# A change to a kernel

A Trainium2 kernel in raw Bass. Each change is traced through the code before it is run; then its result is given, and at the end why.

## The inputs

The reference program's inputs, by name, type and shape:

~~~text
x: float32 [4, 128, 512]
ctx_768: float32 [4, 2048, 384]
mask_BxS_bf1: bool [4, 128]
mask_BxS2_bf1: bool [4, 2048]
L0_xattn_Wq: float32 [512, 128]
L0_xattn_Wk: float32 [384, 128]
L0_xattn_Wv: float32 [384, 512]
L0_xattn_W_film_in: float32 [512, 1024]
L0_xattn_b_film_in: float32 [1024]
L0_xattn_W_film_out: float32 [512, 1024]
L0_xattn_b_film_out: float32 [1024]
L0_xattn_g_norm_in: float32 [512]
L0_xattn_b_norm_in: float32 [512]
L0_xattn_g_norm_out: float32 [512]
L0_xattn_b_norm_out: float32 [512]
L0_xattn_g_ffn: float32 [512]
L0_xattn_b_ffn: float32 [512]
L0_xattn_W1: float32 [512, 2048]
L0_xattn_b1: float32 [2048]
L0_xattn_W2: float32 [2048, 512]
L0_xattn_b2: float32 [512]
L0_xattn_log_dt: float32 [512]
L0_xattn_A_re: float32 [512, 64]
L0_xattn_A_im: float32 [512, 64]
L0_xattn_C_re: float32 [512, 64]
L0_xattn_C_im: float32 [512, 64]
L0_xattn_D_skip: float32 [512]
L0_xattn_mod_gate: float32 []
L0_attn_Wq: float32 [512, 512]
L0_attn_Wk: float32 [512, 512]
L0_attn_Wv: float32 [512, 512]
L0_attn_Wo: float32 [512, 512]
L0_ffn_gate_w: float32 [16, 512]
L0_ffn_w1: float32 [16, 512, 1024]
L0_ffn_w2: float32 [16, 1024, 512]
~~~

## The kernel

This version passes the check below. Parts that the changes do not touch are left out, as marked.

~~~python
import math
from contextlib import ExitStack
import numpy as np
import concourse.bass as bass
from concourse import mybir
P = 128
B, T, D = 4, 128, 512
G, DV = 2048, 384
XH, DH = 4, 32
TOPK = 32
NCH = 32
NST = 64
HID = 4 * D
NH = 16
E, F, CAP = 16, 1024, 80
KD = D // P
KV = DV // P
GC, GT = G // 512, G // P
NT = B * XH
LA, LB = 8, 16
SCALE = 1.0 / math.sqrt(DH)
EPS = 1e-5
MASKED = -1.0e30
TAKEN = -3.0e38
ROUND = float(1.5 * 2 ** 23)
TWO_PI = 6.283185
NSLOT = E * CAP
# ... lines 28 to 35 stand in the diff
VECS = ("b2", "g_out", "b_out")
QKV_BANK = (6, 7, 6, 7, 0, 1, 2, 3, 6, 7, 0, 1)
# ... lines 38 to 44 stand in the diff
    _at += _w
NCONST = _at
NEAR = CONST["fxa"][0]
def shape_constants():
    c = np.zeros((P, NCONST), np.float32)
    def put(name, a):
        at, w = CONST[name]
        c[:, at:at + w] = a
    s = np.arange(P)[:, None].astype(np.float64)
    f = np.arange(P)[None, :].astype(np.float64)
    ang = 2 * np.pi * s * f / (2 * P)
    nyq = (-1.0) ** np.arange(P)
    put("ident", np.eye(P))
    put("fxa", np.cos(ang))
    fxb = -np.sin(ang)
    put("fkb", fxb)
    fxb = fxb.copy(); fxb[:, 0] = nyq
    put("fxb", fxb)
    fkp = np.cos(ang); fkp[:, 0] = nyq
    put("fkp", fkp)
    w = np.where(np.arange(P) == 0, 1.0, 2.0)[:, None] / (2 * P)
    put("ga", w * np.cos(ang.T))
    gb = -w * np.sin(ang.T)
    gb[0, :] = nyq / (2 * P)
    put("gb", gb)
    q = np.arange(P)
    put("causal", np.where(q[None, :] > q[:, None], MASKED, 0.0))
# ... lines 72 to 78 stand in the diff
    put("sign", 2 * top - 1)
    put("mhalf", -0.5)
    put("one", 1.0)
    put("sel", (q[:, None] % B == np.arange(B)[None, :]).astype(float))
    put("spare", NSLOT + P * np.arange(2 * B)[None, :] + q[:, None])
    return c
def sums_until(i):
    return 3 * (i // XH) + max(i % XH, 1)
def build(nc, I, out, xrows, yrows, kdram):
    fp32, bf16, u32, u8 = mybir.dt.float32, mybir.dt.bfloat16, mybir.dt.uint32, mybir.dt.uint8
    ALU, ACT, AX = mybir.AluOpType, mybir.ActivationFunctionType, mybir.AxisListType
    ctx = ExitStack()
    with ctx:
# ... lines 92 to 97 left out
        S_ = Sems()
        X = sb("X", [P, B, D])
        XT = sb("XT", [P, B, D])
        TT = sb("TT", [P, KD, D])
# ... lines 102 to 137 left out
        PR = sb("PR", [P, B, E])
# ... lines 139 to 141 left out
        OH = sb("OH", [P, B, 2, E])
        PICK = sb("PICK", [P, B, E], bf16)
        TRIB = sb("TRIB", [P, P], bf16)
        RK = sb("RK", [P, B, E])
        RT = sb("RT", [P, B, E])
# ... lines 147 to 152 left out
        GWT = sb("GWT", [P, KD, E])
        SCU = sb("SCU", [P, B, 2], u32)
        SC2 = sb("SC2", [P, B, 2])
# ... lines 156 to 162 left out
        AR = sb("AR", [P, AR_W])
        def at(off, *shape):
            n = int(np.prod(shape))
            assert off + n <= AR_W
            v = AR[:, off:off + n]
            if len(shape) == 2:
                v = v.rearrange("p (a b) -> p a b", b=shape[1])
            elif len(shape) == 3:
                v = v.rearrange("p (a b c) -> p a b c", b=shape[1], c=shape[2])
            return v
# ... lines 173 to 176 left out
        W = [at(23552, G), X[:, :, :].rearrange("p b d -> p (b d)")]
        DS = TT[:, :, :].rearrange("p k d -> p (k d)")
# ... lines 179 to 181 left out
        SA = [at(31744 + 512 * n, D) for n in range(4)] + [CCT[:, n, :] for n in range(3)] \
            + [TT[:, n, :] for n in range(3)] + [at(31744 + 512 * n, D) for n in range(2)]
# ... lines 184 to 201 left out
        CTT, XL = at(15360, KD, B * T), at(17408, B, D)
# ... lines 203 to 212 left out
        ZRO = at(5632, D)
        XG = at(15872, NXC, D)
        XET = at(8192, KD, NSLOT + TAIL)
        EW = [at(0, 2, KD * F), at(29696, 2, KD * F), at(21504, 2, KD * F)]
        EW1 = [w.rearrange("p a (k n) -> p a k n", k=KD) for w in EW]
        EW2 = [w.rearrange("p a (k n) -> p a k n", k=F // P) for w in EW]
        GA = at(15872, B, 2, D)
        H, HTL = CCT[:, 0:2, :].rearrange("p a b -> p (a b)"), CCT[:, 2, :]
        HT = TT[:, 0:2, :].rearrange("p a (b c) -> p (a b) c", c=P)
        HTT = TT[:, 2, :].rearrange("p (a b) -> p a b", b=P)
# ... lines 223 to 228 stand in the diff
            o, w = CONST[name]
            return CST[0:rows, o:o + w]
        ident = c("ident")
        PS = ctx.enter_context(nc.psum_tensor("PS", [P, 8, 512], fp32))
        block = ctx.enter_context(nc.Block())
        class Chain:
            def __init__(self, eng, name):
                self.eng, self.sem, self.n = eng, S_[name], 0
            def __call__(self, ins):
                self.n += 1
# ... lines 239 to 241 left out
        def _(eng):
            def load(dst, src, sem):
                eng.dma_start(dst, src).then_inc(S_[sem], 16)
            ctxv = I["ctx"].rearrange("b (j p) d -> b p j d", p=P)
            cxtv = I["ctxT"].rearrange("b (j p) g -> b p j g", p=P)
            def load_ctxT(n):
                b, k = divmod(n, GC)
                load(CXT[n if n < 4 else n % 2], cxtv[b, :, :, k * 512:k * 512 + 512],
                     f"ld_cxt{n if n < 4 else n % 2}")
            def load_ctx(b):
                for k in range(GC):
                    load(CTX[:, 4 * k:4 * k + 4, :], ctxv[b, :, 4 * k:4 * k + 4, :], f"ld_ctx{k}")
            load(X[:, :, :], I["x"].rearrange("b t d -> t b d"), "ld_x")
            load(CST[:, 0:NEAR], I["consts"][:, 0:NEAR], "ld_c")
            load(WK[:, :, :], I["Wk"].rearrange("(k p) n -> p k n", p=P), "ld_wk")
            load_ctxT(0)
            load(WQ[:, :, :], I["Wq"].rearrange("(k p) n -> p k n", p=P), "ld_w")
            load_ctxT(1)
            load(MU8[:, :].rearrange("p g -> p g"),
# ... lines 261 to 266 left out
            for n, a in ((2, "C_re"), (3, "C_im")):
                for half in (0, NST):
                    load(ABC[half:half + NST, n, :], I[a], "ld_cf")
            load(CST[:, NEAR:NCONST], I["consts"][:, NEAR:NCONST], "ld_far")
            load(TM8[:, :], I["mask_x"], "ld_small")
            load(MG[:, :], I["mod_gate"].partition_broadcast(P), "ld_small")
            load(DSK[:, :], I["D_skip"], "ld_small")
            load(B1[:, :], I["b1"], "ld_small")
            load(GWT[:, :, :], I["gate_w"].rearrange("(k p) e -> p k e", p=P), "ld_small")
            load(GFF[:, :], I["g_ffn"], "ld_small")
            load(BFF[:, :], I["b_ffn"], "ld_small")
            eng.wait_ge(S_["zero"], 1)
            eng.dma_start(xrows[0:NSLOT, :].rearrange("(c p) d -> p c d", p=P),
                          ZRO.unsqueeze(1).broadcast_to([P, NXC, D])).then_inc(S_["st_zero"], 16)
# ... lines 281 to 295 left out
            for k in range(KD):
                load(WFI[k], I["W_film_in"][k * P:(k + 1) * P, :], "ld_wfi")
            load(G_IN, I["g_in"].partition_broadcast(P), "ld_vin")
            load(B_IN, I["b_in"].partition_broadcast(P), "ld_vin")
            eng.wait_ge(S_["s_ps"], GC * NPH)
            load(WV[:, :, :], I["Wv"].rearrange("(k p) n -> p k n", p=P), "ld_wv")
# ... lines 302 to 304 left out
            for v, a in ((BFI, "b_film_in"), (BFO, "b_film_out")):
                load(v.rearrange("p a b -> p (a b)"), I[a].partition_broadcast(P), "ld_bf")
            eng.wait_ge(S_["masked"], NT - 2)
            for k in range(2):
                load(WFO[k], I["W_film_out"][k * P:(k + 1) * P, :], "ld_wfo")
            eng.wait_ge(S_["masked"], NT)
            for k in range(2, KD):
                load(WFO[k], I["W_film_out"][k * P:(k + 1) * P, :], "ld_wfo")
            kv = kdram.rearrange("(g d) (a m) -> (d a) g m", d=16, m=LB)
            eng.wait_ge(S_["diag"], 4)
            eng.dma_start(kv, RD).then_inc(S_["st_k"], 16)
            eng.wait_ge(S_["st_k"], 16)
            load(KRAW, kdram.rearrange("(k p) l -> p k l", p=P), "ld_k")
            eng.wait_ge(S_["added"], 3 * B)
            load(X[:, :, :], I["x"].rearrange("b t d -> t b d"), "ld_x")
            eng.wait_ge(S_["cc_ps"], B)
            load(W1[:, :, :], I["W1"].rearrange("(k p) n -> p k n", p=P), "ld_w1")
            eng.wait_ge(S_["ct_ps"], KD + 1)
            for n in VECS:
                load(VEC[n], I[n].partition_broadcast(P), "ld_vec")
            eng.wait_ge(S_["x3"], B)
            load(W2[:, :, :], I["W2"].rearrange("(k p) n -> p k n", p=P), "ld_w2")
            eng.wait_ge(S_["f1_ps"], HID // P)
            for n, a in enumerate(("Aq", "Ak", "Av", "Ao")):
                load(WTR[:, n, :, :], I[a].rearrange("(k p) n -> p k n", p=P), f"ld_attn{n}")
            w1v = I["w1"].rearrange("e (k p) n -> e p k n", p=P)
            w2v = I["w2"].rearrange("e (k p) n -> e p k n", p=P)
            def load_half(s):
                for x in range(2):
                    if s in UP:
                        load(EW1[s % 3][:, x, :, :], w1v[2 * UP.index(s) + x], f"ld_e{s % 3}")
                    else:
                        load(EW2[s % 3][:, x, :, :], w2v[2 * DOWN.index(s) + x], f"ld_e{s % 3}")
            eng.wait_ge(S_["f2_ps"], B)
            load_half(0)
            eng.wait_ge(S_["av_ps"], 4)
            load_half(1)
            eng.wait_ge(S_["o_ps"], B)
# ... lines 343 to 350 stand in the diff
                else:
                    eng.wait_ge(S_["m2_ps"], DOWN.index(s - 3) + 1)
                load_half(s)
            for b in range(B):
                eng.wait_ge(S_["fin"], b + 1)
                eng.dma_start(out[b], X[:, b, :]).then_inc(S_["st_out"], 16)
            eng.wait_ge(S_["st_out"], 16 * B)
        @block.gpsimd
        def _(eng):
            link = Chain(eng, "pool_chain")
            def rstd(n, lo=0, hi=B):
                eng.wait_ge(S_["var"], n)
                eng.tensor_tensor(RS[:, lo:hi], VE[:, lo:hi], c("mhalf")[:, lo:hi], ALU.pow).then_inc(S_["rstd"], 1)
# ... lines 364 to 387 left out
            def magnitudes(q):
# ... lines 389 to 391 left out
                for lo, hi in ((0, NST), (NST, 0)):
                    eng.dma_start(PW[hi:hi + NST], PM[lo:lo + NST]).then_inc(S_["swap"], 16)
# ... lines 394 to 403 left out
            def gains(b):
                eng.wait_ge(S_["xn"], b + 1)
                link(eng.tensor_tensor(XL[:, b, :], XL[:, b, :], G_IN, ALU.mult))
                eng.tensor_tensor(XL[:, b, :], XL[:, b, :], B_IN, ALU.add).then_inc(S_["xlg"], 1)
            def ratios():
                are, aim, cr, ci = (ABC[:, n, :] for n in range(4))
                tt, ts = eng.tensor_tensor, eng.tensor_scalar
# ... lines 411 to 421 left out
            def coefficients():
                tt, ts = eng.tensor_tensor, eng.tensor_scalar
                mul, add, sub = ALU.mult, ALU.add, ALU.subtract
                eng.wait_ge(S_["s4"], 4)
                link(ts(SA[6], SA[5], 1.0, None, add))
                link(tt(SA[4], SA[6], SA[4], mul))
                link(tt(SA[2], SA[2], SA[2], mul))
                link(ts(SA[2], SA[2], -2.0, None, mul))
# ... lines 430 to 436 left out
                link(ts(A1, SA[2], c("sign"), 1.0, mul, mul))
# ... lines 438 to 444 left out
            eng.tensor_scalar(SELB[:, :], c("sel"), 1.0, None, ALU.mult).then_inc(S_["selb"], 1)
# ... lines 446 to 448 left out
            eng.tensor_tensor(RS2[:, :], VE2[:, :], c("mhalf"), ALU.pow).then_inc(S_["rstd"], 1)
# ... lines 450 to 468 left out
            eng.wait_ge(S_["gate"], 4)
# ... lines 470 to 472 left out
            eng.tensor_scalar(IDB[:, :], ident, 1.0, None, ALU.mult).then_inc(S_["maskb"], 1)
# ... lines 474 to 476 left out
                rstd(4 + b, b, b + 1)
            for b in range(B):
                rstd(8 + 2 * b, b, b + 1)
                rstd(9 + 2 * b, b, b + 1)
            for b in range(B):
                rstd(16 + b, b, b + 1)
            eng.wait_ge(S_["st_zero"], 16)
            eng.wait_ge(S_["slots"], 1)
            for b in range(B):
                for k in range(2):
# ... lines 487 to 493 stand in the diff
                for k in range(2):
                    eng.indirect_dma_start(GA[:, b, k, :], None, yrows, bass.IndirectOffsetOnAxis(
                        ap=SLU[:, b, k:k + 1], axis=0)).then_inc(S_[f"ld_g{b}"], 16)
        @block.scalar
        def _(eng):
            link = Chain(eng, "act_chain")
            def columns(b, bank, ps, done):
                eng.wait_ge(S_[ps], b + 1)
                eng.activation(TT[:, :, b * T:(b + 1) * T], PS[:, bank, :].rearrange("p (a b) -> p a b", b=T),
                               ACT.Copy).then_inc(S_[done], 1)
            def context_keys(b, chunks):
                for k in chunks:
# ... lines 506 to 509 left out
                    eng.activation(KT[b % 2][:, k * 512:(k + 1) * 512], PS[:, 4 + n % 2, :], ACT.Copy)\
                       .then_inc(S_["kt_sb"], 1)
            def scores(m, chunks):
                for k in chunks:
                    n = GC * m + k
                    eng.wait_ge(S_["s_ps"], n + 1)
                    for j in range(2):
# ... lines 517 to 519 left out
                        eng.activation(SC[i % NSC][:, k * 512:(k + 1) * 512], PS[:, 2 * (k % 2) + j, :], ACT.Copy)\
                           .then_inc(S_["s_sb"], 1)
            def exponentials(m):
                eng.wait_ge(S_["topk"], m + 1)
                pair = [(i, V32[:, i % 4, :], SM[:, i % 4, :]) for i in (2 * m, 2 * m + 1)]
                for i, v, a in pair:
                    link(eng.activation(a[:, 0:1], v[:, 0:1], ACT.Copy, scale=-SCALE))
# ... lines 527 to 537 left out
            def attended_rows(b, part):
                for k in part:
# ... lines 540 to 542 left out
                    eng.activation(AT[:, 4 * k:4 * k + 4, :], PS[:, 5 + k % 2, :]
                                   .rearrange("p (a b) -> p a b", b=P), ACT.Copy).then_inc(S_["at_sb"], 1)
            def attended(b):
                eng.wait_ge(S_["cc_ps"], b + 1)
                eng.activation(CC[:, :], PS[:, 6, 0:DV], ACT.Copy, scale=TM[:, b:b + 1]).then_inc(S_["cc_sb"], 1)
                eng.wait_ge(S_["cct_ps"], b + 1)
                eng.activation(CCT[:, :, b * T:(b + 1) * T], PS[:, 6, 0:DV].rearrange("p (a b) -> p a b", b=P),
                               ACT.Copy).then_inc(S_["cct_sb"], 1)
            def lag_turns(q):
# ... lines 552 to 554 left out
                for k in range(LA):
                    eng.activation(ZA[:, :, k], ut, ACT.Identity, bias=c("off1"), scale=float(LB * k))
            def step_turns(q):
                ut = UT[:, q * P:(q + 1) * P]
                for k in range(LB):
                    last = eng.activation(ZT[:, k, :], ut, ACT.Identity, bias=c("off1"), scale=float(k))
                last.then_inc(S_["turn"], 1)
            def powers(q):
# ... lines 563 to 566 left out
                eng.preload_act_table_set("natural_log_exp_and_others")
# ... lines 568 to 573 left out
            def text_columns(b, bank):
                eng.wait_ge(S_["tr_ps"], b + 1)
                eng.activation(TT[:, :, b * T:(b + 1) * T], PS[:, bank, :].rearrange("p (a b) -> p a b", b=T),
                               ACT.Copy).then_inc(S_["tr_sb"], 1)
# ... lines 578 to 588 left out
            eng.activation(QT[:, 0:T], PS[:, 6, 0:T], ACT.Copy).then_inc(S_["q_sb"], 1)
# ... lines 590 to 601 left out
            eng.preload_act_table_set("natural_log_exp_and_others")
            for m in range(NPH + 1):
# ... lines 604 to 606 left out
                if late:
# ... lines 608 to 617 left out
                    if q == 3:
# ... lines 619 to 621 left out
                        for b in range(B):
                            eng.activation(XL[:, b, :], XT[:, b, :], ACT.Identity, bias=NB2[:, b:b + 1],
                                           scale=RS2[:, b:b + 1]).then_inc(S_["xn"], 1)
                else:
# ... lines 626 to 632 left out
                    if m == 0:
# ... lines 634 to 636 left out
                        eng.activation(QT[:, T:B * T], PS[:, 6, T:B * T], ACT.Copy).then_inc(S_["q_sb"], 1)
                    if m == 2:
                        eng.wait_ge(S_["ld_small"], 16 * 7)
                        link(eng.activation(TM[:, :], TM8[:, :], ACT.Copy))
# ... lines 641 to 646 left out
            for k in range(KD):
                eng.wait_ge(S_["ct_ps"], k + 1)
                eng.activation(CTT[:, k, 0:3 * T], PS[:, k, 0:3 * T], ACT.Copy, scale=MG[:, 0:1])\
                   .then_inc(S_["ct_sb"], 1)
            eng.wait_ge(S_["ld_bf"], 32)
            for v in (BFI, BFO):
                eng.activation(v[:, 0, :], v[:, 0, :], ACT.Identity, bias=c("one"), scale=MG[:, 0:1])\
                   .then_inc(S_["gate"], 1)
                eng.activation(v[:, 1, :], v[:, 1, :], ACT.Copy, scale=MG[:, 0:1]).then_inc(S_["gate"], 1)
# ... lines 656 to 658 left out
            eng.activation(KTD[:, :], PS[:, 5, :], ACT.Copy).then_inc(S_["ktd"], 1)
            eng.wait_ge(S_["ct_ps"], KD + 1)
            eng.activation(CTT[:, :, 3 * T:B * T], PS[:, 0, :].rearrange("p (a b) -> p a b", b=T),
                           ACT.Copy, scale=MG[:, 0:1]).then_inc(S_["ct_sb"], 1)
            eng.wait_ge(S_["spec_ps"], 1)
            for dst, bank in ((KA, 4), (KP, 5), (KB, 7)):
                eng.activation(dst[:, :], PS[:, bank, :], ACT.Copy).then_inc(S_["spec"], 1)
            def ffn_columns(b):
                eng.wait_ge(S_["th_ps"], b + 1)
                for k in range(KD):
                    last = eng.activation(TT[:, k, b * T:(b + 1) * T], PS[:, 5, k * P:(k + 1) * P], ACT.Identity,
# ... lines 670 to 678 left out
            for b in range(3):
                columns(b, 4 + b % 2, "ta_ps", "ta_sb")
            for n in range(12):
                if n == 3:
                    columns(3, 5, "ta_ps", "ta_sb")
                eng.wait_ge(S_["qkv_ps"], n + 1)
                dst = VA[:, n, :] if n < 3 else QA[:, n - 3, :] if n < 7 else KS[:, n - 7, :] if n < 11 else VA[:, 3, :]
                eng.activation(dst, PS[:, QKV_BANK[n], :], ACT.Copy).then_inc(S_["qkv_sb"], 1)
            eng.preload_act_table_set("natural_log_exp_and_others")
            def row_reciprocals(u):
                eng.wait_ge(S_["av_ps"], u + 1)
# ... lines 690 to 693 left out
            for u in range(4):
                for j in range(4):
                    n = 4 * u + j
                    eng.wait_ge(S_["a_shift"], n + 1)
                    eng.activation(PB[:, j, :], PB[:, j, :], ACT.Exp, scale=SCALE).then_inc(S_["a_exp"], 1)
                if u:
                    row_reciprocals(u - 1)
                for j in range(4):
                    n = 4 * u + j
                    eng.wait_ge(S_["pt_ps"], n + 1)
                    if u and j == 0:
# ... lines 705 to 715 stand in the diff
                    eng.wait_ge(S_["ht_ps"], 3 * m)
                eng.activation(H[:, 0:512], PS[:, 4, :], ACT.Gelu).then_inc(S_["h_sb"], 1)
                eng.activation(H[:, 512:1024], PS[:, 5, :], ACT.Gelu).then_inc(S_["h_sb"], 1)
                eng.activation(HTL, PS[:, 6, :], ACT.Gelu).then_inc(S_["h_sb"], 1)
            pair_gelu(0)
            for m in range(NPAIR):
                if m + 1 < NPAIR:
                    pair_gelu(m + 1)
                y, yt, st = Y[m % 2], YT[m % 2], f"st_y{m % 2}"
                eng.wait_ge(S_["m2_ps"], m + 1)
                if m >= 2:
                    eng.wait_ge(S_[st], 16 * 6 * (m // 2))
                eng.activation(y, PS[:, m % 2, :], ACT.Copy).then_inc(S_["y_sb"], 1)
                eng.activation(yt, PS[:, 2, 0:256], ACT.Copy).then_inc(S_["y_sb"], 1)
                if m + 1 < NPAIR:
                    eng.wait_ge(S_["y_sb"], 2 * (m + 1))
                    for x in range(2):
                        r = (2 * m + x) * CAP
                        eng.dma_start(yrows[r:r + ROWS, :], y[ROWS * x:ROWS * x + ROWS, :]).then_inc(S_[st], 16)
                        for n in range(2):
                            q = ROWS * x + 32 * n
                            eng.dma_start(yrows[r + ROWS:r + CAP, 256 * n:256 * n + 256], yt[q:q + TAIL, :])\
                               .then_inc(S_[st], 16)
        @block.vector
        def _(eng):
# ... lines 741 to 749 left out
            def normal(src, b, n, gain=None, bias=None, done=None):
                eng.wait_ge(S_["rstd"], n)
                last = eng.tensor_scalar(XL[:, b, :], src[:, b, :], MV[:, b, 0:1], RS[:, b:b + 1],
                                         ALU.subtract, ALU.mult)
                if gain is not None:
                    link(last)
                    link(eng.tensor_tensor(XL[:, b, :], XL[:, b, :], gain, ALU.mult))
                    last = eng.tensor_tensor(XL[:, b, :], XL[:, b, :], bias, ALU.add)
                if done:
                    last.then_inc(S_[done], 1)
                else:
                    link(last)
            def exact(i):
# ... lines 763 to 769 left out
                exact_link(eng.tensor_scalar(XW, XW, TAKEN, None, ALU.is_equal))
# ... lines 771 to 795 left out
            def settle(m):
                for g in range(4):
                    last = eng.reduce_sum(FQ[:, g:g + 1], FL[32 * g:32 * g + 32, :], AX.X)
                link(last)
                link(eng.reduce_max(FT[:, 0:1], FQ[:, :], AX.X))
                link(eng.transpose(FTT[:, :], FT[:, :]))
                link(eng.reduce_max(FM[0:1, :], FTT[0:1, :], AX.X))
# ... lines 803 to 820 left out
            def diagonal(q):
                eng.wait_ge(S_["g_ps"], q + 1)
                m = c("diag").unsqueeze(1).broadcast_to([P, P, 4])
                link(eng.tensor_tensor(GD.rearrange("p (a b) -> p a b", b=4),
                                       PS[:, 7, :].rearrange("p (a b) -> p a b", b=4), m, ALU.mult))
                eng.reduce_sum(RD[:, GRPS * q:GRPS * (q + 1), :],
                               GD.rearrange("p (a b c) -> p a b c", b=LB, c=4), AX.X).then_inc(S_["diag"], 1)
            eng.wait_ge(S_["ld_x"], 16)
            first = stats(X, 0)
            count[0] += 1
            for b in range(1, B):
                link(eng.bn_stats(out=BN[:, b, :], in_=X[:, b, :]))
# ... lines 833 to 835 left out
            for b in range(B):
                eng.wait_ge(S_["rstd"], min(b, 1) + first)
                eng.tensor_scalar(XT[:, b, :], X[:, b, :], MV[:, b, 0:1], RS[:, b:b + 1],
# ... lines 839 to 849 left out
            tt, ts = eng.tensor_tensor, eng.tensor_scalar
            mul, add, sub = ALU.mult, ALU.add, ALU.subtract
            link(tt(UT, DTE[:, :], aim, mul))
            ts(UT, UT, 1.0 / (2 * math.pi), None, mul).then_inc(S_["ut"], 1)
            link(tt(AL, DTE[:, :], are, mul))
            eng.wait_ge(S_["ut"], 1)
            link(ts(SA[0], UT, 0.5, None, mul))
            link(ts(SA[1], SA[0], ROUND, -ROUND, add, add))
            link(tt(SA[2], SA[0], SA[1], sub))
            link(ts(SA[1], UT, ROUND, -ROUND, add, add))
# ... lines 860 to 863 left out
            link(ts(RDEN[:, :], RDEN[:, :], 0.5, None, mul))
# ... lines 865 to 885 left out
            def modulate(b):
                xl = XL[:, b, :]
# ... lines 888 to 890 left out
                link(tt(xl, xl, US, mul))
                link(tt(xl, PS[:, 1, :], xl, add))
                tt(xl, xl, BFI[:, 1, :], add).then_inc(S_["x2"], 1)
# ... lines 894 to 901 left out
            eng.wait_ge(S_["gate"], 4)
# ... lines 903 to 907 left out
            for b in range(B):
# ... lines 909 to 915 left out
                if b:
                    normal(XT, b - 1, 3 + b, done="xl")
# ... lines 918 to 928 left out
            normal(XT, 3, 7, done="xl")
# ... lines 930 to 932 left out
            for b in range(B):
# ... lines 934 to 936 left out
                normal(XT, b, stats(XT, b), VEC["g_out"], VEC["b_out"])
                link(tt(X[:, b, :], X[:, b, :], XL[:, b, :], add))
                normal(X, b, stats(X, b), done="xl")
            def shift(u):
                for j in range(4):
# ... lines 942 to 944 left out
                    link(eng.reduce_max(WM[:, j, :], s, AX.X))
                    if u:
                        eng.wait_ge(S_["pt_ps"], n - 3)
                    tt(PB[:, j, :].rearrange("p (a b) -> p a b", b=T), s,
                       WM[:, j, :].unsqueeze(2).broadcast_to([P, B, T]), sub).then_inc(S_["a_shift"], 1)
            shift(0)
            for u in range(4):
                if u + 1 < 4:
                    shift(u + 1)
                eng.wait_ge(S_["a_rec"], u + 1)
                tt(TT[:, u, :], PS[:, 6, :], ARC, mul).then_inc(S_["ao_sb"], 1)
                eng.wait_ge(S_["ao_sb"], u + 1)
            for b in range(B):
# ... lines 958 to 968 stand in the diff
            for k in range(2):
                link(tt(OH[:, :, k, :], c("expert").unsqueeze(1).broadcast_to([P, B, E]),
                        I8F[:, :, k:k + 1].broadcast_to([P, B, E]), ALU.is_equal))
            tt(PICK[:, :, :], OH[:, :, 0, :], OH[:, :, 1, :], add).then_inc(S_["pick"], 1)
            eng.wait_ge(S_["pick"], 1)
            eng.wait_ge(S_["rk_ps"], 1)
            link(eng.tensor_copy(RK[:, :, :], PS[:, 6, 0:B * E].rearrange("p (a b) -> p a b", b=E)))
            for k in range(2):
                link(tt(RT[:, :, :], RK[:, :, :], OH[:, :, k, :], mul))
                link(eng.reduce_sum(R2[:, :, k], RT[:, :, :], AX.X))
            link(ts(OKW[:, :, :], R2[:, :, :], float(CAP), None, ALU.is_lt))
            spare = c("spare").rearrange("p (a b) -> p a b", b=2)
            link(eng.scalar_tensor_tensor(out=SL[:, :, :], in0=I8F[:, :, :], scalar=float(CAP), in1=R2[:, :, :],
                                          op0=mul, op1=add))
            link(tt(SC2[:, :, :], SL[:, :, :], spare, sub))
# ... lines 984 to 989 stand in the diff
            link(tt(RT[:, :, :], RT[:, :, :], PICK[:, :, :], mul))
            link(ts(RT[:, :, :], RT[:, :, :], -1.0, None, add))
            link(tt(WS[:, :, 0], V8[:, :, 0], V8[:, :, 1], add))
            link(ts(WS[:, :, 0], WS[:, :, 0], 1e-6, None, add))
            link(eng.reciprocal(WS[:, :, 0], WS[:, :, 0]))
            link(tt(WT2[:, :, :], V8[:, :, 0:2], WS[:, :, 0:1].broadcast_to([P, B, 2]), mul))
            link(tt(WT2[:, :, :], WT2[:, :, :], OKW[:, :, :], mul))
            for x in range(2):
                link(ts(LW[:, :, :], I8F[:, :, :], float(E - 2 + x), None, ALU.is_equal))
                link(tt(LW[:, :, :], LW[:, :, :], WT2[:, :, :], mul))
                link(tt(LS[:, :, x], LW[:, :, 0], LW[:, :, 1], add))
                link(tt(WT2[:, :, :], WT2[:, :, :], LW[:, :, :], sub))
            link(eng.memset(OHT[0], 0.0))
            link(eng.memset(OHT[1], 0.0))
            for b in range(B):
                for x in range(2):
                    rank, w = RT[:, b, E - 2 + x:E - 1 + x], LS[:, b, x:x + 1]
                    link(ts(OHM[:, b, ROWS * x:ROWS * x + ROWS], c("slot")[:, 0:ROWS], rank, w, ALU.is_equal, mul))
                    for n in range(2):
                        q = ROWS * x + 32 * n
                        link(ts(OHT[n][:, b, q:q + TAIL], c("slot")[:, ROWS:CAP], rank, w, ALU.is_equal, mul))
# ... lines 1011 to 1021 stand in the diff
            for m in range(NPAIR):
                for n in range(XCH[m], XCH[m + 1]):
                    row_columns(n, GRP[m] + n - XCH[m])
                for j, dst in enumerate((HT[:, 0:4, :], HT[:, 4:8, :], HTT)):
                    g = GRP[m + 1] - 3 + j
                    eng.wait_ge(S_["ht_ps"], 3 * m + j + 1)
                    eng.tensor_copy(dst, PS[:, (3, 7)[g % 2], :].rearrange("p (a b) -> p a b", b=P))\
                       .then_inc(S_["tg_sb"], 1)
            for b in range(B):
                eng.wait_ge(S_[f"ld_g{b}"], 32)
                for k in range(2):
                    link(eng.scalar_tensor_tensor(out=X[:, b, :], in0=GA[:, b, k, :], scalar=WT2[:, b, k:k + 1],
                                                  in1=X[:, b, :], op0=mul, op1=add))
            for b in range(B):
                eng.wait_ge(S_["last_ps"], b + 1)
                tt(X[:, b, :], X[:, b, :], PS[:, (4, 5, 3, 7)[b], :], add).then_inc(S_["fin"], 1)
        @block.tensor
        def _(eng):
            mm = eng.matmul
            def tr(dst, src, rows=P, **kw):
                return eng.transpose(dst, src, c("ident", rows)[:, 0:rows])
# ... lines 1043 to 1047 left out
            def queries(lo, hi):
                eng.wait_ge(S_["tr_sb"], hi)
                for k in range(KD):
                    last = mm(PS[:, 6, lo * T:hi * T], WQ[:, k, :], TT[:, k, lo * T:hi * T],
                              start=k == 0, stop=k == KD - 1)
                last.then_inc(S_["q_ps"], 1)
            def columns(b, bank, xl, done):
                eng.wait_ge(S_["xl"], xl + b + 1)
                for k in range(KD):
                    last = tr(PS[:, bank, k * P:(k + 1) * P], XL[:, b, k * P:(k + 1) * P])
                last.then_inc(S_[done], 1)
            def context_keys(b, chunks):
                for k in chunks:
                    n = GC * b + k
                    slot = n if n < 4 else n % 2
                    eng.wait_ge(S_[f"ld_cxt{slot}"], 16 * (n // 2 if n >= 4 else 1) if slot < 2 else 16)
                    if n >= 2:
                        eng.wait_ge(S_["kt_sb"], n - 1)
                    for j in range(KV):
                        last = mm(PS[:, 4 + n % 2, :], WK[:, j, :], CXT[slot][:, j, :],
                                  start=j == 0, stop=j == KV - 1)
                    last.then_inc(S_["kt_ps"], 1)
            def scores(m, chunks):
# ... lines 1071 to 1073 left out
                for k in chunks:
# ... lines 1075 to 1078 left out
                    for j in range(2):
                        h = 2 * (m % 2) + j
                        r = slice(DH * h, DH * h + DH)
                        mm(PS[:, 2 * (k % 2) + j, :], QT[r, t], KT[b % 2][r, cols], start=True, stop=False)
                    for j in range(2):
                        h = 2 * (m % 2) + j
                        r = slice(DH * h, DH * h + B)
                        last = mm(PS[:, 2 * (k % 2) + j, :], SELB[r, b:b + 1].broadcast_to([B, P]), MROW[r, cols], start=False, stop=True)
# ... lines 1087 to 1098 left out
            def context_rows(b):
                eng.wait_ge(S_["at_sb"], 4 * (b + 1))
                for g in range(GT):
                    if g % 4 == 0:
                        eng.wait_ge(S_[f"ld_ctx{g // 4}"], 16 * (b + 1))
                    last = mm(PS[:, 6, 0:DV], AT[:, g, :], CTX[:, g, :], start=g == 0, stop=g == GT - 1)
# ... lines 1105 to 1110 left out
            def lags(q):
                eng.wait_ge(S_["powers"], q + 1)
                eng.wait_ge(S_["steps"], q + 1)
                if q:
                    eng.wait_ge(S_["diag"], q)
                for g in range(GRPS):
                    for j in range(4):
                        d = slice(16 * g + 4 * j, 16 * g + 4 * j + 4)
                        last = mm(PS[32 * j:32 * j + 32, 7, 64 * g:64 * g + 64],
# ... lines 1120 to 1163 left out
            def film(b, w, bank, sem):
                for j in range(2):
                    for k in range(KD):
                        last = mm(PS[:, bank + j, :], CTT[:, k, b * T:(b + 1) * T], w[k][:, j * D:(j + 1) * D],
# ... lines 1168 to 1177 left out
            def transform(b):
                eng.wait_ge(S_["x2"], b + 1)
                eng.wait_ge(S_["yf"], b)
                for n, m in enumerate(("fxa", "fxb")):
                    last = mm(PS[:, 2 + n, :], c(m), XL[:, b, :], start=True, stop=True)
                last.then_inc(S_["xf_ps"], 1)
            def inverse(b):
                eng.wait_ge(S_["yf"], b + 1)
                eng.wait_ge(S_["x3"], b)
                mm(PS[:, 4, :], c("ga"), U[0], start=True, stop=False)
                mm(PS[:, 4, :], c("gb"), U[2], start=False, stop=True).then_inc(S_["y_ps"], 1)
# ... lines 1189 to 1191 left out
            for k in range(KD):
                for j in range(KV):
                    last = mm(PS[:, k, 0:3 * T], WV[:, j, k * P:(k + 1) * P], CCT[:, j, 0:3 * T],
# ... lines 1195 to 1209 left out
            for k in range(KD):
                for j in range(KV):
                    last = mm(PS[:, 0, k * T:(k + 1) * T], WV[:, j, k * P:(k + 1) * P], CCT[:, j, 3 * T:B * T],
# ... lines 1213 to 1215 left out
            for m, bank in (("fxa", 4), ("fkp", 5), ("fkb", 7)):
                last = mm(PS[:, bank, :], c(m), KTD[:, :], start=True, stop=True)
# ... lines 1218 to 1223 left out
            for b in range(1, B):
# ... lines 1225 to 1231 left out
                columns(b - 1, 5, 0, "th_ps")
            def up(f, lo, hi):
                for k in range(KD):
                    last = mm(PS[:, f % 8, lo * T:hi * T], W1[:, k, f * P:(f + 1) * P], TT[:, k, lo * T:hi * T],
# ... lines 1236 to 1242 left out
            columns(3, 5, 0, "th_ps")
# ... lines 1244 to 1251 left out
            for b in range(B):
                for f in range(HID // P):
                    last = mm(PS[:, b, :], GEL[:, f, b * T:(b + 1) * T], W2[:, f, :], start=f == 0, stop=f == HID // P - 1)
                last.then_inc(S_["f2_ps"], 1)
                if b:
                    if b == 3:
                        eng.wait_ge(S_["ta_sb"], 1)
                    columns(b - 1, 4 + (b - 1) % 2, B, "ta_ps")
            def project(n):
                if n in QKV_LAST:
                    eng.wait_ge(S_["qkv_sb"], QKV_LAST[n] + 1)
                for k in range(KD):
                    if n < 3 or n == 11:
                        blk = slice(min(n, 3) * P, min(n, 3) * P + P)
                        last = mm(PS[:, QKV_BANK[n], :], TT[:, k, blk], WTR[:, 2, k, :], start=k == 0, stop=k == KD - 1)
                    else:
                        a, m = divmod(n - 3, 4)
                        last = mm(PS[:, QKV_BANK[n], :], WTR[:, a, k, m * P:(m + 1) * P], TT[:, k, :],
# ... lines 1270 to 1276 left out
            columns(3, 5, B, "ta_ps")
# ... lines 1278 to 1282 left out
            def block_scores(u):
                for j in range(4):
                    if u:
                        eng.wait_ge(S_["a_shift"], 4 * u - 3 + j)
                    mm(PS[:, j, :].rearrange("p (a b) -> p a b", b=T), IDB[:, :],
                       CMB[:, :].unsqueeze(1).broadcast_to([P, B, T]), start=True, stop=False)
                for b in range(B):
                    t = slice(b * T, (b + 1) * T)
                    for j in range(4):
                        r = slice(DH * j, DH * j + DH)
                        last = mm(PS[:, j, t], QA[r, u, t], KS[r, u, t], start=False, stop=b == B - 1)
# ... lines 1294 to 1304 left out
            def block_values(u):
# ... lines 1306 to 1308 left out
                for b in range(B):
                    t = slice(b * T, (b + 1) * T)
                    for j in range(4):
                        r, h = slice(DH * j, DH * j + DH), 4 * u + j
                        mm(PS[r, 6, t], VA[:, b, DH * h:DH * h + DH], PBT[:, j, t], start=True, stop=True)
                for j in range(4):
                    r = slice(DH * j, DH * j + DH)
                    last = mm(PS[r, 7, :], c("ones")[:, 0:DH], PBT[:, j, :], start=True, stop=True)
                last.then_inc(S_["av_ps"], 1)
            eng.wait_ge(S_["maskb"], 3)
            block_scores(0)
            for u in range(4):
                if u + 1 < 4:
                    block_scores(u + 1)
                block_transposes(u)
                block_values(u)
            eng.wait_ge(S_["ao_sb"], 4)
# ... lines 1326 to 1332 stand in the diff
            for b in range(B):
                for k in range(KD):
                    last = mm(PS[:, 4 + b, :], TT[:, k, b * T:(b + 1) * T], WTR[:, 3, k, :], start=k == 0, stop=k == KD - 1)
# ... lines 1336 to 1346 stand in the diff
                for j in range(b + 1):
                    last = mm(PS[:, 6, b * E:(b + 1) * E], TRIB[:, :] if j == b else ONEB[:, :], PICK[:, j, :],
                              start=j == 0, stop=j == b)
            last.then_inc(S_["rk_ps"], 1)
            def row_columns(n, g):
                eng.wait_ge(S_[f"ld_xg{n // 2}"], 16)
                if g >= 2:
                    eng.wait_ge(S_["tg_sb"], g - 1)
                for k in range(KD):
                    last = tr(PS[:, (3, 7)[g % 2], k * P:(k + 1) * P], XG[:, n, k * P:(k + 1) * P])
                last.then_inc(S_["xg_ps"], 1)
# ... lines 1358 to 1366 stand in the diff
                            x, at_ = q // 2, a + CAP * (q // 2) + 32 * (q % 2)
                            mm(PS[32 * q:32 * q + 32, 4 + j, :], XET[:, k, at_:at_ + 32],
                               w[:, x, k, 512 * j:512 * j + 512], start=k == 0, stop=k == KD - 1)
                for k in range(KD):
                    for q in range(4):
                        x, j, at_ = q // 2, q % 2, a + CAP * (q // 2) + ROWS
                        last = mm(PS[32 * q:32 * q + 32, 6, :], XET[:, k, at_:at_ + 32],
                                  w[:, x, k, 512 * j:512 * j + 512], start=k == 0, stop=k == KD - 1)
                last.then_inc(S_["m1_ps"], 1)
            def pair_down(m):
                w, s = EW2[DOWN[m] % 3], DOWN[m]
                eng.wait_ge(S_[f"ld_e{s % 3}"], 32 * (s // 3 + 1))
                eng.wait_ge(S_["tg_sb"], GRP[m + 1])
                if m:
                    eng.wait_ge(S_["y_sb"], 2 * m)
                for f in range(F // P):
                    for q in range(4):
                        mm(PS[32 * q:32 * q + 32, m % 2, :], HT[:, f, 32 * q:32 * q + 32], w[:, q // 2, f, :],
                           start=f == 0, stop=f == F // P - 1)
                for f in range(F // P):
                    for q in range(4):
                        x, n = q // 2, q % 2
                        at_ = ROWS * x + 32 * (f // 4)
# ... lines 1390 to 1404 stand in the diff
                eng.wait_ge(S_["h_sb"], 3 * (m + 1))
                for j in range(3):
                    g = GRP[m + 1] - 3 + j
                    eng.wait_ge(S_["tg_sb"], g - 1)
                    for f in range(4):
                        src = H[:, (4 * j + f) * P:(4 * j + f + 1) * P] if j < 2 else HTL[:, f * P:(f + 1) * P]
                        last = tr(PS[:, (3, 7)[g % 2], f * P:(f + 1) * P], src)
                    last.then_inc(S_["ht_ps"], 1)
                if m + 1 < NPAIR:
                    pair_up(m + 1)
                pair_down(m)
            eng.wait_ge(S_["y_sb"], 2 * NPAIR)
            for b in range(B):
                t, bank = slice(b * T, (b + 1) * T), (4, 5, 3, 7)[b]
                mm(PS[:, bank, :], OWM[:, t], Y[(NPAIR - 1) % 2], start=True, stop=False)
                mm(PS[:, bank, 0:256], OWT[0][:, t], YT[(NPAIR - 1) % 2], start=False, stop=False)
                mm(PS[:, bank, 256:512], OWT[1][:, t], YT[(NPAIR - 1) % 2], start=False, stop=True)\
# ... lines 1422 to 1432 left out
def kernel(**inputs):
# ... lines 1434 to 1458 left out
    yrows = nc.dram_tensor("expert_rows", (NSLOT - 2 * CAP, D), _mybir.dt.float32, kind="Internal").ap()
# ... lines 1460 to 1463 left out
~~~

## The check

Each version is built for the chip and then run in the instruction-level simulator with its race detector on. The run must end, and the outputs must be finite and agree with the reference within bounds. A version can fail by a data race, a semaphore race, a deadlock, NaN or inf, wrong values, a read of memory that it has not written, or a refusal by the build. The simulator fills memory that was never written with NaN and refuses most reads of bytes that still belong to an earlier tile.

## Change 1, to the kernel above

~~~diff
--- before.py
+++ after.py
@@ -28,8 +28,9 @@
 NROW = NSLOT + 2 * B * T
 NXC = NSLOT // P
 NPAIR, ROWS, TAIL = E // 2, 64, CAP - 64
-XCH = [min((2 * CAP * (m + 1) + TAIL - 1) // P + 1, NXC) for m in range(NPAIR)] + [NXC]
-GRP = [5 + 3 * m + XCH[m] - XCH[0] for m in range(NPAIR + 1)]
+FIRST = 2 * CAP + TAIL
+XCH = [1] + [min((2 * CAP * (m + 1) + TAIL - 1) // P + 1, NXC) for m in range(1, NPAIR)] + [NXC]
+GRP = [3 + 3 * m + XCH[m] - XCH[0] for m in range(NPAIR + 1)]
 UP = [max(2 * m - 1, 0) for m in range(NPAIR)]
 DOWN = [min(2 * m + 2, 2 * NPAIR - 1) for m in range(NPAIR)]
 NPH, NSC = NT // 2, 5
@@ -38,7 +39,7 @@
 QKV_LAST = {2: 0, 3: 1, 8: 2, 9: 3, 10: 4, 11: 5}
 CONST = {}
 _at = 0
-for _n, _w in [("ident", P), ("diag", 4), ("off1", 1), ("sign", 1), ("mhalf", 4), ("sel", B), ("one", 1), ("slot", CAP),
+for _n, _w in [("ident", P), ("diag", 4), ("off1", 1), ("sign", 1), ("mhalf", 4), ("sel", B), ("one", 1), ("slot", FIRST),
                ("expert", E), ("spare", 2 * B), ("fxa", P), ("fxb", P), ("fkp", P), ("fkb", P), ("ga", P), ("gb", P),
                ("causal", P), ("tri", P), ("ones", P)]:
     CONST[_n] = (_at, _w)
@@ -72,7 +73,7 @@
     put("tri", (q[:, None] < q[None, :]).astype(float))
     put("ones", 1.0)
     put("diag", (q[:, None] // LA % 4 == np.arange(4)[None, :]).astype(float))
-    put("slot", np.arange(CAP)[None, :])
+    put("slot", np.arange(FIRST)[None, :])
     put("expert", np.arange(E)[None, :])
     top = (q < NST).astype(float)[:, None]
     put("off1", 0.25 * top)
@@ -223,6 +224,7 @@
         YT = [TT[:, 3, 0:256], TT[:, 3, 256:512]]
         Y = [XT[:, 0, :], XT[:, 1, :]]
         OWM, OWT = XT[:, 2, :], [XT[:, 3, :], KA[:, :]]
+        OHF = at(13824, B, FIRST)
         OHM = KP[:, :].rearrange("p (a b) -> p a b", b=P)
         OHT = [v[:, :].rearrange("p (a b) -> p a b", b=P) for v in (KB, QT)]
         def c(name, rows=P):
@@ -343,8 +345,10 @@
             load_half(2)
             xgv = xrows[0:NSLOT, :].rearrange("(c p) d -> p c d", p=P)
             eng.wait_ge(S_["st_x"], 16 * 2 * B)
+            eng.wait_ge(S_["first_ps"], 2)
             for h in range(NXC // 2):
-                load(XG[:, 2 * h:2 * h + 2, :], xgv[:, 2 * h:2 * h + 2, :], f"ld_xg{h}")
+                lo = max(2 * h, 1)
+                load(XG[:, lo:2 * h + 2, :], xgv[:, lo:2 * h + 2, :], f"ld_xg{h}")
             for s in range(3, 2 * NPAIR):
                 if s - 3 in UP:
                     eng.wait_ge(S_["m1_ps"], UP.index(s - 3) + 1)
@@ -487,7 +491,7 @@
                     eng.indirect_dma_start(xrows, bass.IndirectOffsetOnAxis(ap=SCU[:, b, k:k + 1], axis=0),
                                            XL[:, b, :], None).then_inc(S_["st_x"], 16)
             eng.wait_ge(S_["gslots"], 1)
-            eng.wait_ge(S_["xg_ps"], NXC)
+            eng.wait_ge(S_["xg_ps"], NXC - 1)
             eng.wait_ge(S_["st_y0"], 16 * 6 * (NPAIR // 2))
             eng.wait_ge(S_["st_y1"], 16 * 6 * (NPAIR // 2 - 1))
             for b in range(B):
@@ -705,11 +709,18 @@
                         eng.wait_ge(S_["av_ps"], u)
                     eng.activation(PBT[:, j, :], PS[:, 4 + j % 2, :], ACT.Copy).then_inc(S_["pt_sb"], 1)
             row_reciprocals(3)
+            eng.preload_act_table_set("sigmoid_and_others")
             for b in range(B):
                 columns(b, b % 2, "tm_ps", "tm_sb")
             eng.wait_ge(S_["lg_ps"], 1)
-            eng.activation(PR[:, :, :], PS[:, 2, 0:B * E].rearrange("p (a b) -> p a b", b=E),
-                           ACT.Sigmoid).then_inc(S_["probs"], 1)
+            eng.activation(PR[:, 0:3, :], PS[:, 2, 0:3 * E].rearrange("p (a b) -> p a b", b=E), ACT.Sigmoid)\
+               .then_inc(S_["probs"], 1)
+            eng.wait_ge(S_["lg_ps"], 2)
+            eng.activation(PR[:, 3, :], PS[:, 3, 0:E], ACT.Sigmoid).then_inc(S_["probs"], 1)
+            for j in range(2):
+                eng.wait_ge(S_["first_ps"], j + 1)
+                eng.activation(XET[:, 2 * j:2 * j + 2, 0:FIRST], PS[:, j, 0:2 * FIRST]
+                               .rearrange("p (a b) -> p a b", b=FIRST), ACT.Copy).then_inc(S_["first_sb"], 1)
             def pair_gelu(m):
                 eng.wait_ge(S_["m1_ps"], m + 1)
                 if m:
@@ -958,11 +969,9 @@
                 eng.wait_ge(S_["o_ps"], b + 1)
                 link(tt(X[:, b, :], X[:, b, :], PS[:, 4 + b, :], add))
                 stats(X, b)
-                if b:
-                    normal(X, b - 1, 15 + b, done="xl")
-            normal(X, 3, 19, done="xl")
-            eng.wait_ge(S_["probs"], 1)
-            for b in range(B):
+                normal(X, b, 16 + b, done="xl")
+            for b in range(B):
+                eng.wait_ge(S_["probs"], 1 + b // 3)
                 link(eng.max(V8[:, b, :], PR[:, b, :]))
                 link(eng.max_index(I8[:, b, :], V8[:, b, :], PR[:, b, :]))
             link(eng.tensor_copy(I8F[:, :, :], I8[:, :, 0:2]))
@@ -984,6 +993,11 @@
             link(tt(SC2[:, :, :], SC2[:, :, :], OKW[:, :, :], mul))
             link(tt(SC2[:, :, :], SC2[:, :, :], spare, add))
             eng.tensor_copy(SCU[:, :, :], SC2[:, :, :]).then_inc(S_["slots"], 1)
+            eng.wait_ge(S_["av_ps"], 4)
+            for b in range(B):
+                link(ts(OHF[:, b, :], c("slot"), SC2[:, b, 0:1], None, ALU.is_equal))
+                eng.scalar_tensor_tensor(out=OHF[:, b, :], in0=c("slot"), scalar=SC2[:, b, 1:2], in1=OHF[:, b, :],
+                                         op0=ALU.is_equal, op1=add).then_inc(S_["ohf"], 1)
             link(ts(SL[:, :, :], SL[:, :, :], float(NSLOT - 2 * CAP - 1), None, ALU.min))
             eng.tensor_copy(SLU[:, :, :], SL[:, :, :]).then_inc(S_["gslots"], 1)
             link(ts(RT[:, :, :], RK[:, :, :], 1.0, None, add))
@@ -1011,11 +1025,10 @@
             link(eng.memset(XET[:, :, NSLOT:NSLOT + TAIL], 0.0))
             eng.memset(EV3[:, :], 0.0).then_inc(S_["ohl"], 1)
             def row_columns(n, g):
-                eng.wait_ge(S_["xg_ps"], n + 1)
-                eng.tensor_copy(XET[:, :, n * P:(n + 1) * P], PS[:, (3, 7)[g % 2], :]
-                                .rearrange("p (a b) -> p a b", b=P)).then_inc(S_["tg_sb"], 1)
-            for n in range(2):
-                row_columns(n, n)
+                lo = max(n * P, FIRST)
+                eng.wait_ge(S_["xg_ps"], n)
+                eng.tensor_copy(XET[:, :, lo:(n + 1) * P], PS[:, (3, 7)[g % 2], :]
+                                .rearrange("p (a b) -> p a b", b=P)[:, :, lo - n * P:P]).then_inc(S_["tg_sb"], 1)
             for n, dst in enumerate((OWM, OWT[0], OWT[1])):
                 eng.wait_ge(S_["ow_ps"], n + 1)
                 eng.tensor_copy(dst, PS[:, (3, 7)[n % 2], :]).then_inc(S_["tg_sb"], 1)
@@ -1326,7 +1339,7 @@
             def gate(b):
                 eng.wait_ge(S_["tm_sb"], b + 1)
                 for k in range(KD):
-                    last = mm(PS[:, 2, b * E:(b + 1) * E], TT[:, k, b * T:(b + 1) * T], GWT[:, k, :],
+                    last = mm(PS[:, 2 + b // 3, b % 3 * E:(b % 3 + 1) * E], TT[:, k, b * T:(b + 1) * T], GWT[:, k, :],
                               start=k == 0, stop=k == KD - 1)
                 return last
             eng.wait_ge(S_["ld_small"], 16 * 7)
@@ -1336,11 +1349,12 @@
                 last.then_inc(S_["o_ps"], 1)
                 if b >= 2:
                     columns(b - 2, b % 2, 2 * B, "tm_ps")
-            for b in range(2, B):
-                eng.wait_ge(S_["tm_sb"], b - 1)
-                columns(b, b % 2, 2 * B, "tm_ps")
-                gate(b - 2)
-            gate(2)
+            eng.wait_ge(S_["tm_sb"], 1)
+            columns(2, 0, 2 * B, "tm_ps")
+            for b in range(B - 1):
+                last = gate(b)
+            last.then_inc(S_["lg_ps"], 1)
+            columns(3, 1, 2 * B, "tm_ps")
             gate(3).then_inc(S_["lg_ps"], 1)
             eng.wait_ge(S_["pick"], 1)
             for b in range(B):
@@ -1358,9 +1372,11 @@
             def pair_up(m):
                 w, a, s = EW1[UP[m] % 3], 2 * m * CAP, UP[m]
                 eng.wait_ge(S_[f"ld_e{s % 3}"], 32 * (s // 3 + 1))
-                eng.wait_ge(S_["tg_sb"], GRP[m] - 3 if m else 2)
                 if m:
+                    eng.wait_ge(S_["tg_sb"], GRP[m] - 3)
                     eng.wait_ge(S_["h_sb"], 3 * m)
+                else:
+                    eng.wait_ge(S_["first_sb"], 2)
                 for j in range(2):
                     for k in range(KD):
                         for q in range(4):
@@ -1390,15 +1406,22 @@
                         last = mm(PS[32 * q:32 * q + 32, 2, 0:256], HTT[:, f % 4, at_:at_ + 32],
                                   w[:, x, f, 256 * n:256 * n + 256], start=f == 0, stop=f == F // P - 1)
                 last.then_inc(S_["m2_ps"], 1)
-            for n in range(2):
-                row_columns(n, n)
+            eng.wait_ge(S_["ohf"], B)
+            for j in range(2):
+                for x in range(2):
+                    k = 2 * j + x
+                    for b in range(B):
+                        last = mm(PS[:, j, x * FIRST:(x + 1) * FIRST], XL[:, b, k * P:(k + 1) * P], OHF[:, b, :],
+                                  start=b == 0, stop=b == B - 1)
+                last.then_inc(S_["first_ps"], 1)
+            pair_up(0)
             eng.wait_ge(S_["ohl"], 1)
             for n, src in enumerate((OHM, OHT[0], OHT[1])):
-                eng.wait_ge(S_["tg_sb"], n + 1)
+                if n == 2:
+                    eng.wait_ge(S_["tg_sb"], 1)
                 for b in range(B):
                     last = tr(PS[:, (3, 7)[n % 2], b * P:(b + 1) * P], src[:, b, :])
                 last.then_inc(S_["ow_ps"], 1)
-            pair_up(0)
             for m in range(NPAIR):
                 for n in range(XCH[m], XCH[m + 1]):
                     row_columns(n, GRP[m] + n - XCH[m])
~~~

### Trace

1. The diff, in order.
- Constants: FIRST = 176, new XCH and GRP, "slot" widened from 80 to 176 columns.
- OHF is placed at 13824.
- Sync queue: a wait on `first_ps` 2, and the XG loads start at chunk 1.
- Pool: the `xg_ps` wait becomes 9.
- Scalar: a table preload, the sigmoid split over banks 2 and 3, and copies from banks 0 and 1 into XET with `first_sb`.
- Vector: `normal` moved into the same trip, `probs` waited in two steps, OHF built with `ohf`, `row_columns` clipped, and its two early calls removed.
- Tensor: gate(3) goes to bank 3, `lg_ps` is incremented twice, one-hot matmuls fill banks 0 and 1, pair_up(0) comes earlier, and the OW transposes need fewer waits.

2. Tables. NSLOT = 1280 and NXC = 10. XCH = [1,3,4,6,7,8,9,10,10]. GRP[m] = 3+3m+XCH[m]-1 gives 3, 8, 12, 17, 21, 25, 29, 33, 36. Vector increments `tg_sb` three times for OW. In m=0 it adds chunks 1 and 2 (g=3, 4) and three HT groups (g = 5, 6, 7), which makes 8 = GRP[1]. In m=1 chunk 3 is g=8 and HT is g=9..11, total 12 = GRP[2]. In m=7 there is no chunk, HT is g=33..35, total 36. The counts agree.

3. Banks 3 and 7. OW uses 3, 7, 3 with tg counts 1, 2, 3. OW n=2 waits `tg_sb` 1, the evacuation of bank 3. Chunk 1 at g=3 uses bank 7 and waits `tg_sb` 2, the copy of OW n=1. Chunk 2 at g=4 uses bank 3 and waits 3, the copy of OW n=2. HT g=5 waits 4, the copy of g=3. Could OW n=0 hit unread data now that its wait is gone? Bank 3 held gate(3), read by the sigmoid before `probs` 2. Bank 7 held the b=3 output projection, read by Vector's X add. Vector passes both before incrementing `ohl`, on which Tensor waits. Closed.

4. `xg_ps`. The first increment is now chunk 1, and Vector waits `xg_ps` ≥ n, so n=1 waits 1 and n=9 waits 9. Pool waits NXC - 1 = 9, the full total. `ld_xg0` is still one DMA of 16, over XG[:,1:2]. Chunk 0 is neither loaded nor read. Closed.

5. Gate. Tensor order: o b=2 then columns(0,0); o b=3 then columns(1,1); `tm_sb` 1; columns(2,0); gates 0, 1, 2; `lg_ps`; columns(3,1); gate(3); `lg_ps`. Bank 1 is rewritten by columns(3) after gate(1) waited `tm_sb` 2. Scalar runs all four column copies and only then waits `lg_ps` 1. Does that lock? Its fourth copy needs `tm_ps` 4, which Tensor reaches after gate(2), needing only `tm_sb` 3. Gate(3) needs `tm_sb` 4, produced by that copy. No cycle. The sigmoid reads bank 2 while Tensor may write bank 3, which are different banks, and the Trainium skill (PSUM) puts collisions per bank and quadrant. In bank 2 each group finishes before the next start, so clearing bits leaves finished data alone.

6. `probs`. 1 + b//3 gives 1, 1, 1, 2. PR[:,3,:] is written while Vector reads PR rows 0..2, disjoint bytes. Row 3 waits 2. Bank 3's previous users (block scores j=3) were read by Vector's shift before `ao_sb` 4, on which Tensor waits. Closed.

7. `normal(X, b, 16 + b)`. The old calls were b-1 with 15+b, the same pairs, and 3 with 19. Pool runs `rstd(16 + b, b, b + 1)` after the `var` of that b. Each waits only for stats already issued. Closed. `xl` still rises in order of b, ending at 12.

8. OHF placement. OHF covers 13824..14528. XET is 8192..13376, XG begins at 15872, XL is 17408..19456, and the EW halves are 0..8192, 21504..29696 and 29696..37888. None meets OHF. What attention put at 13824 is left out. Vector waits `av_ps` 4 before writing, and it has already passed `o_ps` 4, so Tensor's attention reads are finished.

9. OHF values. SC2 holds the slot when the rank fits and otherwise a spare row ≥ 1280, which matches nothing below 176. SC2's last write is linked. The first OHF write is linked before the in-place `scalar_tensor_tensor`. Scalars are [P,1] fp32 pointers. Tensor waits `ohf` 4, the number of increments.
The matmul contracts tokens: lhsT XL[:, b, kP..] (128×128), rhs OHF (128×176), out [d, slot]. This equals the transposed scattered row, and unused slots become zero, as the zeroed xrows gave.

10. PSUM for the first rows. Two groups of 176 columns make 352 of 512 in bank j. The x=0 group completes all four b before x=1 starts, so its data stays. Banks 0 and 1 were last read by Scalar's copies, and gate(3) waited `tm_sb` 4. Scalar reads bank 0 while Tensor writes bank 1. pair_up(0) waits `first_sb` 2, so pair_down(0), writing bank 0, is ordered after the copies.

11. Coverage of XET. pair_up(0) reads up to 80+64+32 = 176 = FIRST. pair_up(1) reads 160..336: 160..175 from Scalar, 176..383 from chunks 1 and 2, and it waits `tg_sb` 5 = 3 OW + 2 chunks. Chunk 1 writes from lo=176, source columns 48..127, 80 wide on both sides. Vector's tail memset covers 1280..1295 and does not touch Scalar's columns. Before Scalar writes XET, older attention contents there are released through `av_ps`, `ao_sb` and the OHF chain.

12. Earlier pair_up(0). It writes banks 4, 5, 6. Banks 4 and 5 were read by Vector's X adds. Bank 6's ranks were copied to RK by a linked instruction before OHF. `m1_ps` may now let Scalar write H and HTL in CCT sooner, but OHM and OHT live in KP, KB and QT, and the transposes read those. No meeting is seen.

13. XL against the XG load. XG chunks 3..6 cover XL. The scatters finish by `st_x` 128 and Tensor's reads by `first_ps` 2. The sync queue waits on both. Does that wait block Tensor? `first_ps` needs `ohf`, Vector needs nothing later from the sync queue, and `load_half(0)` is queued earlier for pair_up(0). No cycle. Pool's gather into GA waits `xg_ps` 9.

14. Table and space. "sigmoid_and_others" is a set name given by the Trainium skill (ScalarE). It is placed after `row_reciprocals(3)`, and only Copy runs before the sigmoid; the skill puts copy in every set. CST grows by 384 bytes per partition. The SBUF total and the semaphore allocation are left out and cannot be formed.

15. Weighing. Every count, bank reuse and XET column closes. The riskiest new access is the XG load over XL, which Tensor now reads, closed by `eng.wait_ge(S_["first_ps"], 2)`. Next is OHF at 13824, whose old tenant is unseen. The remaining doubt is that tenant and the unseen space total. The forecast is a pass.

Verdict before the run: it passes the check (chance of passing: 88 in 100).

### Result

The version passed the check.

## Why change 1 passed

A near version failed with a data race:

~~~text
RaceCondition: Single-core race (core 0)
WRITE(AR) without proper synchronization with prior op READ(AR) which is PE instruction #1078, but this WRITE is only synchronized with PE instructions through #1077. The current op is SDMA packets on HWDGE queue of SP (qSPDynamicHW) engines 0,1,2,3,4,5,6,7,8,9,10,11,12,13,14,15 (#82 on engine 0).
Prior Instruction I-5109 :  PE Matmult wait:S[ohf]>=4 out=[dt.float32@PS_set:[[4096, 128], [1, 176]]] in=[dt.float32@AR_set+13824:[[37888, 128], [1, 176]], dt.float32@AR_set+17408:[[37888, 128], [1, 128]]] start_tensor_calc=True stop_tensor_calc=False tile_size=(128, 128) tile_position=(0, 0) 
[cut]
~~~

From that version to this one:

~~~diff
--- before.py
+++ after.py
@@ -346,4 +346,5 @@
             xgv = xrows[0:NSLOT, :].rearrange("(c p) d -> p c d", p=P)
             eng.wait_ge(S_["st_x"], 16 * 2 * B)
+            eng.wait_ge(S_["first_ps"], 2)
             for h in range(NXC // 2):
                 lo = max(2 * h, 1)
~~~

The easiest place to break is the reload of XG over XL. `XG = at(15872, NXC, D)` spans 15872 to 20992 and XL spans 17408 to 19456, so chunks 3 to 6 lie on XL. Tensor now reads XL late, as `XL[:, b, k * P:(k + 1) * P]` in the one-hot matmuls.

`eng.wait_ge(S_["st_x"], 16 * 2 * B)` covers the scatters that read XL, but not these matmuls. Those start after `slots`, while the matmuls wait for `ohf`, which Vector raises later. The added `eng.wait_ge(S_["first_ps"], 2)` holds the loads until the matmuls of both banks (four groups) are done.

The near version lacks only that line. Its message names a write to AR from the SP queue against the read by PE #1078 (I-5109), a matmul that waits `S[ohf]>=4` and reads AR at 17408 and 13824. The OHF operand at 13824 lies below XG, so the overlap is columns 17408 to 17535, the start of chunk 3, which the h = 1 load writes.

The rule, from the code's addresses and the message, is that a DMA may overwrite bytes only after it is ordered behind their last reader. The wait closes no cycle: `first_ps` needs nothing that is queued on SP after it.

The trace in hindsight. The forecast was right. Step 13 decided it: it placed XG chunks 3 to 6 on XL and named both waits, and step 15 ranked this access first. The recount gives the same XCH and GRP, the same 128 for `st_x`, 9 for `xg_ps`, 4 for `ohf` and 176 columns per group. Two doubts rested on left-out lines: the earlier tenant of 13824 in step 8, and the SBUF total with the semaphore allocation in step 14. The pass settles both for the simulator and the build; no chip run is shown.

To carry over. When a change adds a late reader of a buffer that a DMA later overwrites through an overlapping view, check that the DMA's queue waits for that new reader too, as well as for the older readers, and that the wait closes no cycle.
